# A change to a kernel

A Trainium2 kernel in raw Bass. Each change is traced through the code before it is run; then its result is given, and at the end why.

## The inputs

From the reference program:

~~~python
kernel_name = 'mk_sandwich_d1_jaxref_r4_2e5e98'
~~~

The reference program's inputs, by name, type and shape:

~~~text
L0_attn_hidden: float32 [8, 512, 256]
L0_attn_norm1_w: float32 [256]
L0_attn_norm2_w: float32 [256]
L0_attn_g_wq: float32 [256, 256]
L0_attn_g_kv_down: float32 [256, 64]
L0_attn_g_k_up: float32 [64, 64]
L0_attn_g_v_up: float32 [64, 64]
L0_attn_g_wo: float32 [256, 256]
L0_attn_l_wq: float32 [256, 256]
L0_attn_l_wk: float32 [256, 64]
L0_attn_l_wv: float32 [256, 64]
L0_attn_l_wo: float32 [256, 256]
L0_ffn_gate_w: float32 [256, 8]
L0_ffn_w1: float32 [8, 256, 1024]
L0_ffn_w2: float32 [8, 1024, 256]
L0_ffn_w3: float32 [8, 256, 1024]
~~~

## The kernel

This version passes the check below. Parts that the changes do not touch are left out, as marked.

~~~python
from contextlib import ExitStack
import concourse.bass as bass
from concourse import mybir
import numpy as np
F32 = mybir.dt.float32
F32R = mybir.dt.float32r
BF16 = mybir.dt.bfloat16
U32 = mybir.dt.uint32
I32 = mybir.dt.int32
ALU = mybir.AluOpType
ACT = mybir.ActivationFunctionType
AX = mybir.AxisListType
P = 128
B, S, D = 8, 512, 256
H, KVH, HD, LAT = 16, 4, 16, 64
WIN = 64
E, F = 8, 1024
TT = S // P
DH = D // P
# ... lines 20 to 22 left out
NTOK = B * S
MT = 256
REG = NTOK + MT
NTILES = 2 * NTOK // MT + E - 1
UNROLL = 3
SPARE = UNROLL + 1
ROWS = E * REG + SPARE * MT
XW = D + 4
WGT, TOKEN, SECOND = D, D + 2, D + 3
DUMP = NTOK
# ... lines 33 to 45 left out
ITEMS = ([(0, b) for b in range(4)] + [x for b in range(4, B) for x in ((1, b - 4), (0, b))]
         + [(1, b) for b in range(B - 4, B)])
NK = len(ITEMS)
ITEM = {item: k for k, item in enumerate(ITEMS)}
HALVES = range(-2, NK + 1)
# ... lines 51 to 56 left out
CHUNK0 = [sum(KVH * CPG[l] for l, _ in ITEMS[:k]) for k in range(NK + 1)]
def steps(k):
    return KVH * CPG[ITEMS[max(k, 0)][0] if k < NK else 1]
def after(k, s, kts):
    out = []
    for i in (k - 1, k):
        if 0 <= i < NK:
            l, past = ITEMS[i][0], s + (steps(i) if i < k else 0)
            for g in range(KVH):
# ... lines 66 to 70 left out
PARTS = (2, 0, 1)
WIDE = dict(norm=(1, 3, 4, 6), parts=(1, 2, 4), split=(2, 3, 5), out=(4, 6), turn=7, turned=8,
            project=(9, 11, 13, 15), rope=(10, 12, 14, 16), qk=(18, 19), x=15)
# ... lines 74 to 82 stand in the diff
        "f_turned0", "f_turned1", "logits", "picks", "ranks", "slots")
def tail_flow(b):
    k, n = 2 * b + 5, 2 * b + 6
    at = [(k, 0), (k, 7), (k, 8), (k, 9), (k, 10), (k, 12), (k, 13), (k, 14), (k, 14), (k, 15), (k, 17), (k, 17),
          (k, 18), (k, 18), (k, 19), (n, 0), (n + 1, 1), (n + 1, 3)]
    if b == 3:
        at[16:] = [(n + 1, 8), (n + 1, 9)]
    if b > 3:
        k, n = b + 9, b + 10
# ... lines 92 to 100 stand in the diff
    return [b for b in range(B) if TAILS[b][name] == (k, s)]
def bank_table():
    table, uses = {}, 0
# ... lines 104 to 107 left out
    for k in HALVES:
        at = places(k)
        for s in range(steps(k)):
            if k + 2 < NK and s == at["turn"]:
                for f in range(DH):
# ... lines 113 to 115 left out
            if 0 <= k - 1 < NK and s in at["out"]:
                use(("wo", k - 1, at["out"].index(s)))
            if k + 2 < NK and s in at["project"]:
                use(("project", k + 2, at["project"].index(s)))
            for f in range(DH):
                for b in tails_at(f"f_turn{f}", k, s):
                    use(("turn_f", b, f))
# ... lines 123 to 130 left out
def load_quarter(eng, A, dram, e, q):
# ... lines 132 to 137 left out
class Steps:
    def __init__(self, eng, sem, per_batch, b):
        self.eng, self.sem, self.per_batch = eng, sem, per_batch
        self.base, self.n = b * per_batch, 0
    def did(self, ins):
        ins.then_inc(self.sem, 1)
        self.n += 1
        assert self.n <= self.per_batch
        return ins
    def settle(self):
        self.eng.wait_ge(self.sem, self.base + self.n)
    def end(self):
        assert self.n == self.per_batch, (self.n, self.per_batch)
def spread(ap, dims):
    return bass.AP(ap.tensor, ap.offset, [list(ap.ap[0])] + dims)
def tile_table(nc, dve, A, sb, done):
# ... lines 154 to 169 left out
    steps = Steps(dve, done, 99, 0)
    def K(name):
        at, n = CONST[name]
        return const[:, at:at + n]
    def did(ins):
        steps.did(ins)
        steps.settle()
# ... lines 177 to 198 left out
    at = SURE * UNROLL
# ... lines 200 to 208 left out
def attend(nc, A, dram):
    with ExitStack() as ctx:
        def sb(name, shape, dt=F32):
            return ctx.enter_context(nc.sbuf_tensor(name, shape, dt))
        def pb(name, shape, dt=F32):
            return ctx.enter_context(nc.psum_tensor(name, shape, dt))
        def sem(name):
            return ctx.enter_context(nc.semaphore(name))
# ... lines 217 to 225 left out
        W = [sb(f"W{l}", [P, DH, NPROJ]) for l in range(2)]
        WO = [sb(f"WO{l}", [P, KVH // 2, D]) for l in range(2)]
        gate = sb("gate", [P, DH, E])
        normw = sb("normw", [P, 2, DH])
        down = sb("down", [P, DH, LAT])
        up = sb("up", [LAT, 2 * KVH * HD])
        downT = sb("downT", [LAT, DH, P])
        Hs = sb("Hs", [P, HRING, TT, D])
        xT = sb("xT", [P, DH, S])
# ... lines 235 to 237 left out
        SS = sb("SS", [P, TT, H + KVH])
        RL = sb("RL", [P, TT, H + KVH])
        RS = sb("RS", [P, TT, H + KVH])
        hl_q = sb("hl_q", [P, 2, 2, S], F32R)
        hl_k = sb("hl_k", [KVH * HD, 2, S], F32R)
        QS = A["QS"]
        KS = sb("KS", [P, KVH, 5, S], F32R)
        VA = [sb(f"VA{n}", [P, TT, KVH, 2 * HD]) for n in range(VRING)]
# ... lines 246 to 249 left out
        OT = [sb(f"OT{n}", [P, KVH // 2, S]) for n in range(2)]
        st = sb("st", [P, TT, 6])
        mv = sb("mv", [P, TT, 2])
        vv = sb("vv", [P, TT])
# ... lines 254 to 261 stand in the diff
        mv2 = sb("mv2", [P, TT, 2])
        lnv2 = sb("lnv2", [P, TT])
# ... lines 264 to 266 left out
        ix = sb("ix", [P, TT, 8], U32)
        ixf = sb("ixf", [P, TT, 2])
# ... lines 269 to 276 stand in the diff
        pad_i = sb("pad_i", [P, E], I32)
        base = sb("base", [P, E])
        SC = [pb(f"SC{n}", [P, 1024]) for n in range(2)]
# ... lines 280 to 282 left out
                   for n in range(2)]
        k_stack = [nc.dram_tensor(f"k_stack{n}", [KVH, 2, HD, 2, S], F32, kind="Internal").ap()
# ... lines 285 to 291 stand in the diff
        norm_v, tail_v, table_v = sem("norm_v"), sem("tail_v"), sem("table_v")
        var_ready = [sem(f"var_ready{l}") for l in two]
# ... lines 294 to 302 left out
        k_stacked = [sem(f"k_stacked{g}") for g in range(KVH)]
        q_stacked = [sem(f"q_stacked{g}") for g in range(KVH)]
        scored, exped, pv_done = sem("scored"), sem("exped"), sem("pv_done")
# ... lines 306 to 312 stand in the diff
        weights_v, weights_exp = sem("weights_v"), sem("weights_exp")
        pads_ready, counts_ready = sem("pads_ready"), sem("counts_ready")
        block = ctx.enter_context(nc.Block())
        BANK = bank_table()
        def filled(key):
            n, at = BANK[key]
            return pr_full[n], at + 1
# ... lines 320 to 329 left out
        def release(ins, key):
            ins.then_inc(pr_freed[BANK[key][0]], 1)
        def bank(key):
            return PR[BANK[key][0]]
        @block.sync
        def _(sp):
            def load_x(b):
                if b >= HRING:
                    sp.wait_ge(ff_ready, b - HRING + 1)
                sp.dma_start(Hs[:, b % HRING, :, :], dram["x"][b * S:(b + 1) * S, :].rearrange("(t p) n -> p t n", p=P)
                             ).then_inc(x_in[b % HRING], 16)
            load_x(0)
            sp.dma_start(const[:, :], dram["const"]).then_inc(A["const_in"], 16)
            for l, w in enumerate(("norm1_w", "norm2_w")):
                sp.dma_start(normw[:, l, :], dram[w].rearrange("(a p) -> p a", p=P),
                             allow_slow_non_contiguous=True).then_inc(nw_in, 16)
            sp.dma_start(down[:, :, :], dram["g_kv_down"].rearrange("(a p) n -> p a n", p=P)).then_inc(ups_in, 16)
            sp.dma_start(up[:, 0:KVH * HD], dram["g_k_up"]).then_inc(ups_in, 16)
            sp.dma_start(up[:, KVH * HD:], dram["g_v_up"]).then_inc(ups_in, 16)
            sp.dma_start(W[0][:, :, 0:D], dram["g_wq"].rearrange("(a p) n -> p a n", p=P)).then_inc(wts_in, 16)
            for w, at in (("l_wq", 0), ("l_wk", D), ("l_wv", NQK)):
                v = dram[w].rearrange("(a p) n -> p a n", p=P)
                sp.dma_start(W[1][:, :, at:at + v.shape[2]], v).then_inc(wts_in, 16)
            sp.dma_start(gate[:, :, :], dram["gate_w"].rearrange("(a p) n -> p a n", p=P)).then_inc(wts_in, 16)
            for l, w in enumerate(("g_wo", "l_wo")):
                v = dram[w].rearrange("(m two h d) n -> h two d m n", two=2, h=HPG, d=HD)
                for h in range(HPG):
                    for n in range(2):
                        row = 32 * h + HD * n
# ... lines 359 to 364 stand in the diff
                sp.wait_ge(*freed(("parts", k, n)))
                for part in two:
# ... lines 367 to 373 left out
            def restack(k):
                r = k % 2
                if k >= 2:
                    for g in range(KVH):
# ... lines 378 to 381 left out
            def load_stacks(k, g):
# ... lines 383 to 387 left out
                sp.dma_start(KS[row:row + 64, g, first:first + 3, :].bitcast(F32),
                             bass.AP(ks.tensor, ks.offset, [[S, 4 * HD], [0, 3], [1, S]])).then_inc(k_stacked[g], 16)
                sp.wait_ge(unstacked[g // 2], 32 * (k + 1))
                q = q_stack[r][g // 2, 0, 0, HPG * (g % 2)]
                sp.dma_start(QS[row:row + 64, g, :].bitcast(F32),
                             bass.AP(q.tensor, q.offset, [[2 * HPG * S, 2 * HD], [0, 2], [1, HPG * S]])
                             ).then_inc(q_stacked[g], 16)
            def half(k):
                at = places(k)
                for s in range(steps(k)):
                    if s == 0 and 0 < k < NK:
                        load_stacks(k, KVH - 1)
                    if s == 0 and k == NK:
                        sp.wait_ge(scored, CHUNK0[NK])
                        for q in range(NQ):
                            load_quarter(sp, A, dram, 0, q)
                    for b in tails_at("load", k, s):
                        if b > 0:
                            sp.wait_ge(x1_out, b * 16)
                            sp.wait_ge(f_ready, b)
                        sp.dma_start(Xres[:, :, :], dram["x"][b * S:(b + 1) * S, :].rearrange("(t p) n -> p t n", p=P)
                                     ).then_inc(xres_in, 16)
                    if s == at["split"][2] and 0 <= k + 1 < NK:
# ... lines 411 to 420 left out
                    if 0 <= k < NK - 1:
                        for g in range(KVH - 1):
                            if s == max(CPG[ITEMS[k][0]] * (g + 1) + 1, at["split"][2]):
                                load_stacks(k + 1, g)
                    for b in tails_at("store", k, s):
                        sp.wait_ge(x1_ready, b + 1)
                        sp.dma_start(dram["x1"][b * S:(b + 1) * S, :].rearrange("(t p) n -> p t n", p=P),
# ... lines 428 to 447 stand in the diff
                other = sp.value_load(A["fresh_i"][0:1, 0:1], min_val=0, max_val=1)
                with sp.If(other):
# ... lines 450 to 456 stand in the diff
            nc.gpsimd.memset(pads[:, :, SECOND], -1.0).then_inc(pads_set, 1)
            pool.wait_ge(A["const_in"], 16)
            nc.gpsimd.tensor_copy(pads[:, :, TOKEN], K("dump")).then_inc(pads_set, 1)
            for va in VA:
                nc.gpsimd.memset(va[:, :, :, :], 1.0).then_inc(setup_g, 1)
            for g in range(KVH):
# ... lines 463 to 465 left out
                pool.wait_ge(pads_set, 3)
                pool.wait_ge(setup_g, VRING + 2 * g + 1)
                nc.gpsimd.tensor_copy(KS[row:row + 64, g, 1:, :].rearrange("p v (t k) -> p v t k", t=TT),
                                      spread(const[row:row + 64, at:at + 1], [[P, 4], [0, TT], [1, P]])
                                      ).then_inc(setup_g, 1)
            def half(k):
                at = places(k)
                for s in range(steps(k)):
                    if k + 2 < NK and s in at["rope"]:
                        t = at["rope"].index(s)
                        pool.wait_ge(*freed(("project", k + 2, t)))
                        nc.gpsimd.tensor_tensor(R[:, t, :], R[:, t, :], T2[:, t % 2, :], ALU.add
                                                ).then_inc(rot_ready, 1)
                    for b in tails_at("slots", k, s):
                        pool.wait_ge(slots_ready, b + 1)
                        for t in range(TT):
# ... lines 482 to 489 stand in the diff
        def _(pe):
            mm, tr = nc.tensor.matmul, nc.tensor.transpose
            pe.wait_ge(A["const_in"], 16)
            pe.wait_ge(ups_in, 48)
            for a in range(DH):
                tr(PR[a][0:LAT, 0:P], down[:, a, :], ident).then_inc(setup_pe, 1)
            pe.wait_ge(setup_v, 1)
            for a in range(DH):
                mm(PR[2][:, P * a:P * (a + 1)], downT[:, a, :], up[:, :], start=True, stop=True
                   ).then_inc(setup_pe, 1)
            def block_of(k, g, out, at, stride, kt, off, version):
                q = QS[:, g, kt * P + off:kt * P + off + 1]
                return mm(spread(out[:, at:at + 1], [[stride, HPG], [1, 64]]), KS[:, g, version, kt * P:(kt + 1) * P],
                          spread(q, [[S, HPG], [1, 64]]), start=True, stop=True)
            def full_tile(k, g, out, kt, j):
                q = QS[:, g, j * P:j * P + 1]
                return mm(out, KS[:, g, 0, kt * P:(kt + 1) * P], spread(q, [[S, HPG], [1, P]]),
                          start=True, stop=True)
            def score_chunk(k, i):
# ... lines 509 to 518 left out
                bank = [SC[c % 2][:, 512 * n:512 * (n + 1)] for n in two]
# ... lines 520 to 605 left out
            def turn_f(b, f):
                key = ("turn_f", b, f)
                pe.wait_ge(f_ready, b + 1)
# ... lines 609 to 612 left out
            def logits(b):
                key = ("logits", b)
                for f in range(DH):
                    pe.wait_ge(*freed(("turn_f", b, f)))
# ... lines 617 to 633 left out
            def half(k):
                at = places(k)
                for s in range(steps(k)):
                    units = after(k, s, range(TT))
                    if s == 0 and 0 < k < NK and ITEMS[k][0] > ITEMS[k - 1][0]:
                        pv_unit(*units.pop(0))
                    if 0 <= k < NK and s % 2 == 0:
# ... lines 641 to 644 left out
                    if k + 2 < NK and s == at["turn"]:
                        for f in range(DH):
# ... lines 647 to 649 left out
                    if 0 <= k - 1 < NK and s in at["out"]:
                        project_out(k - 1, at["out"].index(s))
                    if k + 2 < NK and s in at["project"]:
                        project(k + 2, at["project"].index(s))
                    for f in range(DH):
                        for b in tails_at(f"f_turn{f}", k, s):
                            turn_f(b, f)
# ... lines 657 to 660 left out
            for k in HALVES:
                half(k)
        @block.scalar
# ... lines 664 to 672 stand in the diff
            def weights_free(k, g, i):
                l, before = ITEMS[k][0], 4 * (4 * k + g - 1)
                if k == 0 and g == 0:
# ... lines 676 to 682 left out
            def exp_chunk(k, i):
# ... lines 684 to 688 left out
                def exp(bank, at, n, gap, per):
                    src = [[per, HPG], [512, n], [1, per]] if n > 1 else [[per, HPG], [1, per]]
                    dst = [[PW, HPG], [gap, n], [1, per]] if n > 1 else [[PW, HPG], [1, per]]
                    return nc.scalar.activation(spread(probs[:, 0, at:at + 1], dst),
                                                spread(SC[c % 2][:, 512 * bank:512 * bank + 1], src), ACT.Exp, scale=SCALE)
# ... lines 694 to 711 left out
            def split_parts(k, i, n):
# ... lines 713 to 715 left out
                act.wait_ge(*filled(key))
                o = hl_q[:, n, 0, :] if n < 2 else hl_k[:, 0, :]
                pr = bank(key)
                nc.scalar.activation(o, pr[:, :] if n < 2 else pr[0:KVH * HD, :], ACT.Copy).then_inc(hi_done, 1)
            def values(k, t):
# ... lines 721 to 728 left out
                act.wait_ge(*filled(key))
                pr, scale = bank(key), rr1[:, k % 2, t:t + 1]
                nc.scalar.activation(VA[k % VRING][:, t, :, 0:HD], pr[:, NQK:NPROJ].rearrange("p (g d) -> p g d", g=KVH),
                                     ACT.Copy, scale=scale)
# ... lines 733 to 735 left out
            def half(k):
                at = places(k)
                for s in range(steps(k)):
                    if 0 <= k < NK:
                        exp_chunk(k, s)
                    if k + 2 < NK and s == at["turned"]:
                        for f in range(DH if at is not WIDE else 1):
# ... lines 743 to 748 stand in the diff
                        l, b = ITEMS[k + 2]
                        r = rr1[:, k % 2, :]
# ... lines 751 to 759 left out
                        if s in at["rope"]:
                            values(k + 2, at["rope"].index(s))
# ... lines 762 to 773 stand in the diff
                        last.then_inc(ff_ready, 1)
                    for b in tails_at("rstd1", k, s):
                        tail_rsqrt(2 * b + 2)
                    for b in tails_at("ranks", k, s):
# ... lines 778 to 788 stand in the diff
            v.memset(eps_ln[:, :], EPS_LN).then_inc(A["eps_set"], 1)
            v.memset(eps_rms[:, :], EPS_RMS).then_inc(A["eps_set"], 1)
            ns = Steps(dve, norm_v, 1 << 20, 0)
            ts = Steps(dve, tail_v, 1 << 20, 0)
            def stats(src, s, mid, out):
# ... lines 794 to 796 left out
                s.settle()
# ... lines 798 to 800 left out
            def norm_stats(k):
# ... lines 802 to 809 left out
                ns.settle()
                ns.did(v.tensor_tensor(vv[:, :], mv[:, :, 0], mv[:, :, 0], ALU.mult))
                ns.settle()
                v.tensor_tensor(vv[:, :], vv[:, :], mv[:, :, 1], ALU.add).then_inc(var_ready[1], 1)
            def layer_norm_h(b):
                dve.wait_ge(rstd_ready[0], 2 * b + 1)
                ns.did(v.tensor_tensor(vv[:, :], mv[:, :, 1], rr0[:, :], ALU.mult))
                for t in range(TT):
                    h = Hs[:, b % HRING, t, :]
                    last = v.tensor_scalar(h, h, mv[:, t, 0:1], rr0[:, t:t + 1], ALU.subtract, ALU.mult)
                last.then_inc(h_ready, 1)
                ns.settle()
                v.tensor_tensor(vv[:, :], vv[:, :], rr0[:, :], ALU.mult).then_inc(var_ready[0], 1)
            norm_stats(0)
            dve.wait_ge(A["const_in"], 16)
# ... lines 825 to 829 left out
            dve.wait_ge(setup_pe, DH)
# ... lines 831 to 835 left out
            dve.wait_ge(setup_pe, 2 * DH)
# ... lines 837 to 858 left out
            def qk_norm(k):
                dve.wait_ge(qk_rstd, k + 1)
                for t in range(TT):
                    dve.wait_ge(rot_ready, 4 * k + t + 1)
                    r = R[:, t, :].rearrange("p (h d) -> p h d", d=HD)
                    v.scalar_tensor_tensor(r, r, rr1[:, k % 2, t:t + 1], spread(RS[:, t, 0:1], [[1, H + KVH], [0, HD]]),
                                           ALU.mult, ALU.mult).then_inc(qk_ready, 1)
# ... lines 866 to 871 left out
            def normalise(k, g):
# ... lines 873 to 880 left out
                v.reciprocal(inv[:, :], blocks[:, :, HD]).then_inc(sums_inv, 1)
# ... lines 882 to 884 left out
                v.tensor_tensor(filled_, blocks[:, :, 0:HD], spread(inv[:, 0:1], [[1, S // 32], [0, HD]]),
                                ALU.mult).then_inc(scaled, 1)
# ... lines 887 to 889 left out
            def residual(k, u):
                b, key = ITEMS[k][1], ("wo", k, u)
                dve.wait_ge(*filled(key))
                h = Hs[:, b % HRING, 2 * u:2 * u + 2, :]
                release(v.tensor_tensor(h, h, bank(key)[:, :].rearrange("p (t n) -> p t n", t=2), ALU.add), key)
            def tail_1(b):
                for u in two:
                    dve.wait_ge(*freed(("wo", ITEM[(1, b)], u)))
                stats(Hs[:, b % HRING, :, :], ts, st2, mv2).then_inc(var2_ready, 1)
            def tail_2(b):
                dve.wait_ge(rstd2_ready, 2 * b + 1)
                v.scalar_tensor_tensor(bias2[:, :], mv2[:, :, 0], -1.0, rr2[:, :], ALU.mult, ALU.mult
                                       ).then_inc(shifted, 1)
            def tail_x1(b):
                dve.wait_ge(xres_in, 16 * (b + 1))
                dve.wait_ge(ff_ready, b + 1)
                v.tensor_tensor(Xres[:, :, :], Xres[:, :, :], Ff[:, b % 2, :, 0:D], ALU.add).then_inc(x1_ready, 1)
            def tail_stats(b):
                dve.wait_ge(x1_ready, b + 1)
                stats(Xres, ts, st2, mv2).then_inc(var2_ready, 1)
            def tail_3(b):
                dve.wait_ge(rstd2_ready, 2 * b + 2)
                for t in range(TT):
                    last = v.tensor_scalar(Ff[:, b % 2, t, 0:D], Xres[:, t, :], mv2[:, t, 0:1], rr2[:, t:t + 1],
# ... lines 914 to 919 stand in the diff
            def tail_5(b):
                key = ("logits", b)
                dve.wait_ge(*filled(key))
                release(v.tensor_copy(lg[:, :, :], bank(key)[:, 0:TT * E].rearrange("p (t e) -> p t e", t=TT)), key)
# ... lines 924 to 926 left out
                ts.did(last)
                ts.settle()
                for t in range(TT):
                    last = v.max_index(ix[:, t, :], mx[:, t, :], lg[:, t, :])
                ts.did(last)
                ts.settle()
                v.tensor_tensor(diff[:, :], mx[:, :, 1], mx[:, :, 0], ALU.subtract).then_inc(weights_v, 1)
                ts.did(v.tensor_copy(ixf[:, :, :], ix[:, :, 0:2]))
                ts.settle()
                for n in range(2):
                    last = v.tensor_tensor(oh[:, n, :, :], spread(K("expert"), [[0, TT], [1, E]]),
                                           spread(ixf[:, 0, n:n + 1], [[2, TT], [0, E]]), ALU.is_equal)
                ts.did(last)
# ... lines 940 to 945 stand in the diff
                ts.did(v.tensor_tensor(pos[:, :, :], pr[:, 0:TT * E].rearrange("p (t e) -> p t e", t=TT),
                                       spread(base[:, 0:1], [[0, TT], [1, E]]), ALU.add))
                ts.settle()
                release(v.tensor_tensor(base[:, :], base[:, :], pr[:, TT * E:(TT + 1) * E], ALU.add), key)
                for n in range(2):
                    last = v.tensor_tensor(oh[:, n, :, :], oh[:, n, :, :], pos[:, :, :], ALU.mult)
                ts.did(last)
                ts.settle()
                for n in range(2):
# ... lines 955 to 973 stand in the diff
                    for i, g, _ in after(k, s, (TT - 1,)):
                        normalise(i, g)
                    if k + 2 < NK and s == at["turned"]:
                        if at is WIDE:
                            key = ("turn", k + 2, 1)
                            dve.wait_ge(*filled(key))
                            release(v.tensor_copy(xT[:, 1, :], bank(key)[:, :]), key)
                    for i in parts_at("split", k, s):
                        low_part(k + 1, i, PARTS[i])
                    if 0 <= k - 1 < NK and s in at["out"]:
                        residual(k - 1, at["out"].index(s))
                    if k + 2 < NK:
# ... lines 986 to 1000 left out
            v.tensor_copy(pad_i[:, :], base[:, :]).then_inc(pads_ready, 1)
            v.tensor_tensor(counts[:, :], base[:, :], K("region"), ALU.subtract).then_inc(counts_ready, 1)
# ... lines 1003 to 1005 left out
def experts(nc, A, dram):
    with ExitStack() as ctx:
        def sb(name, shape, dt=F32):
            return ctx.enter_context(nc.sbuf_tensor(name, shape, dt))
        def pb(name, shape, dt=F32):
            return ctx.enter_context(nc.psum_tensor(name, shape, dt))
        def sem(name):
            return ctx.enter_context(nc.semaphore(name))
# ... lines 1014 to 1032 left out
        ys = sb("ysb", [P, UNROLL, MT // P, D])
# ... lines 1034 to 1047 left out
        def tiles(eng, tile):
# ... lines 1049 to 1053 left out
            with eng.Fori(SURE, NTILES // UNROLL) as r:
                live = eng.value_load(live_i[0:1, bass.ds(r * UNROLL, 1)], min_val=0, max_val=1)
# ... lines 1056 to 1058 left out
            r = eng.value_load(round_i[0:1, 0:1], min_val=SURE - 1, max_val=NTILES // UNROLL - 1)
            return r * UNROLL + UNROLL - 1, r
        def where_fresh(eng, j, work, otherwise):
            fresh = eng.value_load(fresh_i[0:1, bass.ds(j, 1)], min_val=0, max_val=1)
# ... lines 1063 to 1071 left out
        def _(sp):
            def load_weights(j):
                for q in range(NQ):
                    sp.wait_ge(w_lo, NQ * (j - 1) + q + 1)
                    sp.sem_inc(passed, 1)
                    def load():
                        e = sp.value_load(expert_i[0:1, bass.ds(j, 1)], min_val=0, max_val=E - 1)
                        load_quarter(sp, A, dram, e, q)
                    where_fresh(sp, j, load, lambda: sp.sem_inc(raw_in[q], 48))
            def load_x(j, r, s):
                if not (isinstance(r, int) and r == 0):
                    sp.wait_ge(x_psum, j - UNROLL + 1)
                    sp.wait_ge(dest_ready, j - UNROLL + 1)
                sp.sem_inc(passed, 1)
# ... lines 1086 to 1094 stand in the diff
                ahead = (s + 2) % UNROLL
                load_x(j + 2, r if s == 0 else r + 1, ahead)
                load_weights(j + 1)
# ... lines 1098 to 1104 left out
        def _(pool):
            def tile(j, r, s):
# ... lines 1107 to 1111 left out
                for m in range(MT // P):
                    nc.gpsimd.indirect_dma_start(
                        dram["ys"], bass.IndirectOffsetOnAxis(ap=dest_u[:, s, m:m + 1], axis=0), ys[:, s, m, :], None,
                        compute_op=ALU.add
                    ).then_inc(y_out[s], 16)
            pool.wait_ge(A["zeroed"], 16)
# ... lines 1118 to 1122 left out
        def _(pe):
# ... lines 1124 to 1133 left out
            def first(j, s, f):
# ... lines 1135 to 1141 left out
                for i, (hi, lo) in enumerate(((hi1, lo1), (hi3, lo3))):
                    out = HB[k][:, i * MT:(i + 1) * MT]
                    for a in range(DH):
                        for p, (w, x) in enumerate(((hi, hx), (hi, lx), (lo, hx))):
                            last = mm(out, w[:, a, c], x[:, s, a, :], start=(a == 0 and p == 0),
                                      stop=(a == DH - 1 and p == 2))
# ... lines 1148 to 1170 left out
            j, _ = tiles(pe, tile)
            for f in range(FC - LP, FC):
                second(j, UNROLL - 1, f)
# ... lines 1174 to 1180 stand in the diff
                    if not (isinstance(j, int) and j == 0):
                        act.wait_ge(l2_done, FC * (j - 1) + 2 * q + 2)
                    for raw, hi, _ in quarter(q):
                        last = nc.scalar.activation(hi, raw, ACT.Copy)
# ... lines 1185 to 1192 left out
            def x_high(j, s):
                act.wait_ge(x_psum, j + 1)
                nc.scalar.activation(hx[:, s, :, :], XB[:, :].rearrange("p (a n) -> p a n", a=DH), ACT.Copy
                                     ).then_inc(x_hi, 1)
            def evacuate(j, r, s):
# ... lines 1198 to 1201 left out
                for m in range(MT // P):
                    last = nc.scalar.activation(ys[:, s, m, :], YB[s][:, m, :], ACT.Copy, scale=wsel[:, s, m:m + 1])
# ... lines 1204 to 1207 left out
            def tile(j, r, s):
                for f in range(FC):
# ... lines 1210 to 1216 left out
                    nc.scalar.activation(gate_s[:, k, :], HB[k][:, 0:MT], ACT.Silu).then_inc(silu_done, 1)
# ... lines 1218 to 1224 left out
        def _(dve):
# ... lines 1226 to 1239 left out
            def x_low(j, s):
                dve.wait_ge(x_hi, j + 1)
                v.tensor_tensor(lx[:, s, :, :], XB[:, :].rearrange("p (a n) -> p a n", a=DH),
                                hx[:, s, :, :].bitcast(F32), ALU.subtract).then_inc(x_lo, 1)
            def places(j, r, s):
# ... lines 1245 to 1247 left out
                steps = Steps(dve, dest_v, 3, j)
# ... lines 1249 to 1254 left out
                v.tensor_copy(dest_u[:, s, :], xg[:, s, :, TOKEN]).then_inc(dest_ready, 1)
# ... lines 1256 to 1259 left out
            def tile(j, r, s):
                for f in range(FC):
# ... lines 1262 to 1268 left out
                    v.tensor_tensor(prod[:, k, :], gate_s[:, k, :], HB[k][:, MT:2 * MT], ALU.mult).then_inc(gated, 1)
# ... lines 1270 to 1278 left out
def combine(nc, A, dram):
    with ExitStack() as ctx:
        def sb(name, shape, dt=F32):
            return ctx.enter_context(nc.sbuf_tensor(name, shape, dt))
        def sem(name):
            return ctx.enter_context(nc.semaphore(name))
# ... lines 1285 to 1309 left out
        def _(act):
# ... lines 1311 to 1340 left out
            for n in range(RB):
                act.wait_ge(out_done[n], 16 * (B // RB))
        @block.vector
        def _(dve):
# ... lines 1345 to 1357 left out
            for b in range(B):
# ... lines 1359 to 1363 left out
                s.settle()
# ... lines 1365 to 1371 left out
            shifts(B - 1)
            add_x1(B - 2)
            add_x1(B - 1)
def sandwich(nc, dram, out):
    for name, rows, cols in (("x1", NTOK, D), ("xs", ROWS, XW), ("ys", DUMP + MT, D)):
        dram[name] = nc.dram_tensor(name, [rows, cols], F32, kind="Internal").ap()
    dram["out"] = out
    with ExitStack() as ctx:
        def sb(name, shape, dt=F32):
            return ctx.enter_context(nc.sbuf_tensor(name, shape, dt))
        with nc.sbuf_tensor("QS", [P, KVH, HPG * S], F32R) as QS:
            pass
        raw = sb("raw", [P, KVH, HPG * S])
        A = {"const": sb("const", [P, NCONST]), "eps_ln": sb("eps_ln", [P, 1]), "eps_rms": sb("eps_rms", [P, 1]),
             "counts": sb("counts", [P, E]), "own_f": sb("own_f", [P, NT1, MT // P]),
             "row_i": sb("row_i", [P, NT1], I32),
             "expert_i": sb("expert_i", [P, NT1], I32),
# ... lines 1389 to 1398 stand in the diff
        for n, w in enumerate(("w1", "w3", "w2")):
            A["raw_" + w] = raw[:, n, :].rearrange("p (a n) -> p a n", n=D if w == "w2" else F)
        attend(nc, A, dram)
        A["x1"], A["x1_in"] = sb("x1s", [P, B * TT, D]), ctx.enter_context(nc.semaphore("x1_in"))
        experts(nc, A, dram)
        combine(nc, A, dram)
def constants():
    c = np.zeros((P, NCONST), np.float32)
    def put(name, x):
        at, n = CONST[name]
# ... lines 1409 to 1413 left out
    key = r[None, :]
    for name, at, window in (("maskB0", 64, S), ("maskA", 0, S), ("maskB1", 64, WIN), ("maskC", 128, WIN)):
# ... lines 1416 to 1425 left out
    put("region", np.arange(E)[None, :] * REG)
# ... lines 1427 to 1432 left out
def kernel(**inputs):
# ... lines 1434 to 1445 left out
    dram = {n: nc.dram_tensor(f"in_{n}", a.shape, F32, kind="ExternalInput").ap() for n, a in arrays.items()}
# ... lines 1447 to 1450 left out
~~~

## The check

Each version is built for the chip and then run in the instruction-level simulator with its race detector on. The run must end, and the outputs must be finite and agree with the reference within bounds. A version can fail by a data race, a semaphore race, a deadlock, NaN or inf, wrong values, a read of memory that it has not written, or a refusal by the build. The simulator fills memory that was never written with NaN and refuses most reads of bytes that still belong to an earlier tile.

## Change 1, to the kernel above

~~~diff
--- before.py
+++ after.py
@@ -74,9 +74,10 @@
 NARROW = dict(norm=(2, 4, 2, 4), parts=(0, 0, 1), split=(1, 1, 2), turn=2, turned=3,
               project=(4, 5, 6, 7), rope=(5, 6, 7, 8), out=(9, 10), qk=(10, 10), x=-1)
 ENDING = dict(NARROW, out=(2, 4))
+LAST_OUT = dict(NARROW, out=(2, 3))
 XLOADS = {-1: 3, 0: 4, 1: 5, 5: 6, 7: 7}
 def places(k):
-    return WIDE if steps(k) == 20 else NARROW if k <= 12 else ENDING
+    return WIDE if steps(k) == 20 else NARROW if k <= 12 else ENDING if k < NK else LAST_OUT
 def parts_at(name, k, s):
     return [i for i, at in enumerate(places(k)[name]) if at == s and 0 <= k + 1 < NK]
 FLOW = ("load", "stats0", "rstd0", "shift", "ff", "x1", "stats1", "store", "rstd1", "f", "f_turn0", "f_turn1",
@@ -92,9 +93,10 @@
         at = [(k, 0), (k, 5), (k, 6), (k, 7), (k, 7), (k, 8), (k, 9), (k, 10), (k, 10), (k, 11), (n, 1), (n, 1),
               (n, 2), (n, 2), (n, 3), (n, 4), (n, 6), (n, 8)]
     if n == NK:
-        at[14:] = [(n, 3), (n, 4), (n, 4), (n, 4)]
+        at[5:] = [(k, 10), (k, 11), (k, 11), (n, 0), (n, 0), (n, 4), (n, 4), (n, 4), (n, 4), (n, 5), (n, 5), (n, 5),
+                  (n, 6)]
     if k == NK:
-        at = [(k, s) for s in (5, 5, 5, 5, 5, 5, 5, 6, 6, 6, 7, 7, 7, 7, 8, 8, 10, 10)]
+        at = [(k, s) for s in (1, 4, 5, 5, 5, 6, 6, 7, 6, 7, 7, 7, 7, 7, 8, 8, 8, 9)]
     return dict(zip(FLOW, at))
 TAILS = [tail_flow(b) for b in range(B)]
 def tails_at(name, k, s):
@@ -254,8 +256,7 @@
         lnv = sb("lnv", [P, TT])
         rr0 = sb("rr0", [P, TT])
         rr1 = sb("rr1", [P, 2, TT])
-        Xres = sb("Xres", [P, TT, D])
-        Ff = sb("Ff", [P, 2, TT, XW])
+        Xres, Ff, slot_u, pads = (A[n] for n in ("Xres", "Ff", "slot_u", "pads"))
         bias2 = sb("bias2", [P, TT])
         FT = sb("FT", [P, DH, S])
         st2 = sb("st2", [P, TT, 6])
@@ -269,8 +270,6 @@
         oh = sb("oh", [P, 2, TT, E])
         ohb = sb("ohb", [P, TT, E], BF16)
         pos = sb("pos", [P, TT, E])
-        slot_u = sb("slot_u", [P, TT * 2], U32)
-        pads = sb("pads", [P, MT // P, XW])
         diff, expd, den = (sb(n, [P, TT]) for n in ("diff", "expd", "den"))
         token2 = sb("token2", [P, TT])
         slot_f = sb("slot_f", [P, TT, 2])
@@ -285,7 +284,7 @@
                    for n in range(2)]
         two = range(2)
         wts_in, wo_in = sem("wts_in"), sem("wo_in")
-        pads_set, pads_filled, spare_filled = sem("pads_set"), sem("pads_filled"), sem("spare_filled")
+        pads_set, pads_filled, spare_filled = sem("pads_set"), A["pads_filled"], A["spare_filled"]
         ups_in, nw_in = sem("ups_in"), sem("nw_in")
         setup_v, setup_g, setup_a, setup_pe = sem("setup_v"), sem("setup_g"), sem("setup_a"), sem("setup_pe")
         x_in = [sem(f"x_in{n}") for n in range(HRING)]
@@ -306,7 +305,7 @@
         op_read, sums_inv, scaled, ot_done = sem("op_read"), sem("sums_inv"), sem("scaled"), sem("ot_done")
         xres_in = sem("xres_in")
         var2_ready, ln2_done, rstd2_ready = sem("var2_ready"), sem("ln2_done"), sem("rstd2_ready")
-        x1_ready, x1_out, f_ready = sem("x1_ready"), sem("x1_out"), sem("f_ready")
+        x1_ready, x1_out, f_ready = sem("x1_ready"), A["x1_out"], sem("f_ready")
         shifted, ff_ready = sem("shifted"), sem("ff_ready")
         picks_ready = sem("picks_ready")
         slots_ready, scattered = sem("slots_ready"), A["scattered"]
@@ -359,6 +358,13 @@
                         sp.dma_start(WO[l][row:row + HD, :, :], v[h, n]).then_inc(wo_in, 16)
             load_x(1)
             load_x(2)
+            sp.wait_ge(pads_set, 3)
+            sp.dma_start(dram["ys"].rearrange("(p m) n -> p m n", p=P), spread(pads[:, 0, 0:1], [[0, (DUMP + MT) // P], [1, D]])
+                         ).then_inc(A["zeroed"], 16)
+            for m in range(SPARE):
+                at = E * REG + m * MT
+                sp.dma_start(dram["xs"][at:at + MT, :].rearrange("(m p) n -> p m n", p=P), pads[:, :, :]
+                             ).then_inc(spare_filled, 16)
             def restack_part(k, i):
                 r, n = k % 2, PARTS[i]
                 sp.wait_ge(hi_done, 3 * k + i + 1)
@@ -428,20 +434,11 @@
                                      Xres[:, :, :]).then_inc(x1_out, 16)
             for k in HALVES:
                 half(k)
-            sp.wait_ge(pads_set, 3)
-            sp.dma_start(dram["ys"].rearrange("(p m) n -> p m n", p=P), spread(pads[:, 0, 0:1], [[0, (DUMP + MT) // P], [1, D]])
-                         ).then_inc(A["zeroed"], 16)
-            for m in range(SPARE):
-                at = E * REG + m * MT
-                sp.dma_start(dram["xs"][at:at + MT, :].rearrange("(m p) n -> p m n", p=P), pads[:, :, :]
-                             ).then_inc(spare_filled, 16)
             sp.wait_ge(pads_ready, 1)
-            for e in range(E):
+            for e in range(0, E, 2):
                 at = sp.value_load(pad_i[0:1, e:e + 1], min_val=0, max_val=ROWS - MT)
                 sp.dma_start(dram["xs"][bass.ds(at, MT), :].rearrange("(m p) n -> p m n", p=P), pads[:, :, :]
                              ).then_inc(pads_filled, 16)
-            sp.wait_ge(x1_out, 16 * B)
-            sp.wait_ge(spare_filled, 16 * SPARE)
             sp.wait_ge(A["table_ready"], 1)
             for q in range(NQ):
                 sp.wait_ge(A["raw_in"][q], 48)
@@ -450,7 +447,6 @@
                     load_quarter(sp, A, dram, sp.value_load(A["expert_i"][0:1, 0:1], min_val=0, max_val=E - 1), q)
                 with sp.Else():
                     sp.sem_inc(A["raw_in"][q], 48)
-            sp.wait_ge(pads_filled, 16 * E)
         @block.gpsimd
         def _(pool):
             nc.gpsimd.memset(pads[:, :, 0:TOKEN], 0.0).then_inc(pads_set, 1)
@@ -482,8 +478,8 @@
                             for n in range(2):
                                 c = 2 * t + n
                                 nc.gpsimd.indirect_dma_start(
-                                    dram["xs"], bass.IndirectOffsetOnAxis(ap=slot_u[:, c:c + 1], axis=0),
-                                    Ff[:, b % 2, t, :], None).then_inc(scattered, 16)
+                                    dram["xs"], bass.IndirectOffsetOnAxis(ap=slot_u[:, b % 2, c:c + 1], axis=0),
+                                    Ff[:, b % 2, t, :], None).then_inc(scattered[b % 2], 16)
             for k in HALVES:
                 half(k)
         @block.tensor
@@ -664,9 +660,9 @@
         def _(act):
             act.wait_ge(A["eps_set"], 2)
             nc.scalar.preload_act_table_set("natural_log_exp_and_others")
-            act.wait_ge(A["const_in"], 16)
-            for g in range(KVH):
+            def twin_rows(g):
                 row = 64 - 64 * (g % 2)
+                act.wait_ge(A["const_in"], 16)
                 nc.scalar.activation(QS[row:row + 64, g, :].rearrange("p (n i) -> p n i", i=64),
                                      spread(const[row:row + 64, CONST["ident"][0] + row:CONST["ident"][0] + row + 1],
                                             [[0, HPG * S // 64], [1, 64]]), ACT.Copy).then_inc(setup_a, 1)
@@ -743,6 +739,9 @@
                             key = ("turn", k + 2, f)
                             act.wait_ge(*filled(key))
                             release(nc.scalar.activation(xT[:, f, :], bank(key)[:, :], ACT.Copy), key)
+                        if k < 0:
+                            for g in ((0, 1) if k == -2 else (3,)):
+                                twin_rows(g)
                     for i in parts_at("split", k, s):
                         split_parts(k + 1, i, PARTS[i])
                     if k + 2 < NK:
@@ -762,12 +761,14 @@
                         if s == at["qk"][0]:
                             rsqrt(RS[:, :, :], RL[:, :, :], SS[:, :, :], eps_rms[:, :], 1.0 / HD,
                                   summed, 4 * (k + 3), qk_ln, k + 3, qk_rstd)
+                            if k == -2:
+                                twin_rows(2)
                     for b in tails_at("rstd0", k, s):
                         tail_rsqrt(2 * b + 1)
                     for b in tails_at("ff", k, s):
                         act.wait_ge(shifted, b + 1)
                         if b > 1:
-                            act.wait_ge(scattered, 16 * 2 * TT * (b - 1))
+                            act.wait_ge(scattered[b % 2], 16 * 2 * TT * (b // 2))
                         for t in range(TT):
                             last = nc.scalar.activation(Ff[:, b % 2, t, 0:D], Hs[:, b % HRING, t, :], ACT.Identity,
                                                         scale=rr2[:, t:t + 1], bias=bias2[:, t:t + 1])
@@ -778,11 +779,18 @@
                         act.wait_ge(weights_v, b + 1)
                         nc.scalar.activation(expd[:, :], diff[:, :], ACT.Exp).then_inc(weights_exp, 1)
                     for b in tails_at("f_turned0", k, s):
-                        key = ("turn_f", b, 0)
-                        act.wait_ge(*filled(key))
-                        release(nc.scalar.activation(FT[:, 0, :], bank(key)[:, :], ACT.Copy), key)
+                        for f in range(DH if b == B - 2 else 1):
+                            key = ("turn_f", b, f)
+                            act.wait_ge(*filled(key))
+                            release(nc.scalar.activation(FT[:, f, :], bank(key)[:, :], ACT.Copy), key)
             for k in HALVES:
                 half(k)
+            nc.scalar.preload_act_table(ACT.Silu)
+            act.wait_ge(pads_ready, 1)
+            for e in range(1, E, 2):
+                at = act.value_load(pad_i[0:1, e:e + 1], min_val=0, max_val=ROWS - MT)
+                act.dma_start(dram["xs"][bass.ds(at, MT), :].rearrange("(m p) n -> p m n", p=P), pads[:, :, :]
+                              ).then_inc(pads_filled, 16)
         @block.vector
         def _(dve):
             v = nc.vector
@@ -914,6 +922,8 @@
                                            ALU.subtract, ALU.mult)
                 last.then_inc(f_ready, 1)
             def tail_4(b):
+                if b == B - 2:
+                    return
                 key = ("turn_f", b, 1)
                 dve.wait_ge(*filled(key))
                 release(v.tensor_copy(FT[:, 1, :], bank(key)[:, :]), key)
@@ -940,6 +950,13 @@
                 ts.settle()
                 v.tensor_tensor(ohb[:, :, :], oh[:, 0, :, :], oh[:, 1, :, :], ALU.add).then_inc(picks_ready, 1)
             def tail_6(b):
+                v.tensor_copy(Ff[:, b % 2, :, TOKEN], token2[:, :])
+                dve.wait_ge(weights_exp, b + 1)
+                ts.did(v.tensor_scalar(den[:, :], expd[:, :], 1.0, None, ALU.add))
+                ts.settle()
+                ts.did(v.reciprocal(Ff[:, b % 2, :, WGT], den[:, :]))
+                ts.settle()
+                ts.did(v.scalar_tensor_tensor(Ff[:, b % 2, :, WGT + 1], expd[:, :], 1.0, Ff[:, b % 2, :, WGT], ALU.subtract, ALU.mult))
                 key = ("ranks", b)
                 pr = bank(key)
                 dve.wait_ge(*filled(key))
@@ -955,19 +972,12 @@
                     last = v.tensor_reduce(slot_f[:, :, n], oh[:, n, :, :], AX.X, ALU.add)
                 ts.did(last)
                 ts.settle()
-                v.tensor_copy(Ff[:, b % 2, :, TOKEN], token2[:, :])
                 ts.did(v.tensor_copy(Ff[:, b % 2, :, SECOND], slot_f[:, :, 1]))
-                dve.wait_ge(weights_exp, b + 1)
-                ts.did(v.tensor_scalar(den[:, :], expd[:, :], 1.0, None, ALU.add))
-                ts.settle()
-                ts.did(v.reciprocal(Ff[:, b % 2, :, WGT], den[:, :]))
-                ts.settle()
-                ts.did(v.scalar_tensor_tensor(Ff[:, b % 2, :, WGT + 1], expd[:, :], 1.0, Ff[:, b % 2, :, WGT], ALU.subtract, ALU.mult))
-                if b > 0:
-                    dve.wait_ge(scattered, 16 * 2 * TT * b)
+                if b > 1:
+                    dve.wait_ge(scattered[b % 2], 16 * 2 * TT * (b // 2))
                 ts.settle()
                 ts.did(v.tensor_scalar(token2[:, :], token2[:, :], float(S), None, ALU.add))
-                v.tensor_copy(slot_u[:, :], slot_f[:, :, :].rearrange("p t k -> p (t k)")).then_inc(slots_ready, 1)
+                v.tensor_copy(slot_u[:, b % 2, :], slot_f[:, :, :].rearrange("p t k -> p (t k)")).then_inc(slots_ready, 1)
             def half(k):
                 at = places(k)
                 for s in range(steps(k)):
@@ -1086,9 +1096,13 @@
                 at = sp.value_load(row_i[0:1, bass.ds(j, 1)], min_val=0, max_val=ROWS - MT)
                 sp.dma_start(xg[:, s, :, :], dram["xs"][bass.ds(at, MT), :].rearrange("(m p) n -> p m n", p=P)
                              ).then_inc(x_in[s], 16)
-            sp.wait_ge(A["scattered"], 16 * 2 * TT * B)
+            sp.wait_ge(A["spare_filled"], 16 * SPARE)
+            for n in range(2):
+                sp.wait_ge(A["scattered"][n], 16 * 2 * TT * (B // 2))
+            sp.wait_ge(A["pads_filled"], 16 * E)
             load_x(0, 0, 0)
             load_x(1, 0, 1)
+            sp.wait_ge(A["x1_out"], 16 * B)
             sp.dma_start(A["x1"][:, :, :].rearrange("p (b t) n -> p b (t n)", t=TT),
                          dram["x1"].rearrange("(b p t) n -> p b (t n)", p=P, t=TT)).then_inc(x1_in, 16)
             def tile(j, r, s):
@@ -1174,7 +1188,6 @@
         SPLIT = {4: (0, 1), 6: (1, 1), 0: (2, 0), 2: (3, 0)}
         @block.scalar
         def _(act):
-            nc.scalar.preload_act_table(ACT.Silu)
             def split(j, q):
                 def high():
                     act.wait_ge(raw_in[q], 48 * (j + 2))
@@ -1389,10 +1402,15 @@
              "fresh_i": sb("fresh_i", [P, NT1], I32),
              "live_i": sb("live_i", [P, NT1], I32),
              "round_i": sb("round_i", [P, 1], I32),
+             "Xres": sb("Xres", [P, TT, D]), "Ff": sb("Ff", [P, 2, TT, XW]),
+             "slot_u": sb("slot_u", [P, 2, TT * 2], U32), "pads": sb("pads", [P, MT // P, XW]),
+             "pads_filled": ctx.enter_context(nc.semaphore("pads_filled")),
+             "spare_filled": ctx.enter_context(nc.semaphore("spare_filled")),
+             "x1_out": ctx.enter_context(nc.semaphore("x1_out")),
              "table_ready": ctx.enter_context(nc.semaphore("table_ready")),
              "QS": QS,
              "raw_in": [ctx.enter_context(nc.semaphore(f"raw_in{q}")) for q in range(NQ)],
-             "scattered": ctx.enter_context(nc.semaphore("scattered")),
+             "scattered": [ctx.enter_context(nc.semaphore(f"scattered{n}")) for n in range(2)],
              "zeroed": ctx.enter_context(nc.semaphore("zeroed")),
              "const_in": ctx.enter_context(nc.semaphore("const_in")),
              "eps_set": ctx.enter_context(nc.semaphore("eps_set"))}
~~~

### Trace

1. Hunks in order.
- LAST_OUT gives k = NK out=(2, 3).
- tail_flow is rewritten for b=6 and b=7.
- Xres, Ff, slot_u (now [P, 2, 8]) and pads move into A. So do pads_filled, spare_filled and x1_out.
- SP zero and spare DMAs move ahead of the halves. Its pad DMAs cover even e only, and three waits leave.
- The scatter uses slot_u[:, b % 2] and scattered[b % 2].
- ACT: twin_rows is deferred to k=-2 and k=-1; the ff wait is per parity; FT f=1 for b=6 moves from DVE to ACT; the Silu preload and odd-e pad DMAs follow the halves.
- DVE tail_4 returns early for b=6, and tail_6 writes weights first.
- The experts phase gains the waits and loses its preload.

2. Item table. ITEMS has 16 entries, NK=16, and items 12 to 15 are (1,4) to (1,7). For b=6, k=15 and n=16. For b=7, k=16. `at[5:]` must supply 18-5 = 13 pairs; the list has 3+2+4+3+1 = 13. The b=7 tuple has 18. The last step used in half 15 is (15,11). The narrow table reaches rope step 10 and the old flow already used (k,11), so 12 steps exist.

3. Half 16, outputs. Residuals for item 15 now run at steps 2 and 3, and `tail_1(7)` at step 4 waits `freed(("wo", 15, u))`. DVE's own residual calls release these in earlier steps, so no self-deadlock arises. Is u=1 at step 3 too early? In residual, u picks token tiles 2u and 2u+1, while normalise(k, g) scales a whole group after tile TT-1. The contraction over heads therefore needs all groups for u=0 as well, and u=0 already stood at step 2.

4. Half 16, b=6. f is at step 0: `tail_3(6)` waits rstd2_ready 14, given by ACT's rstd1(6) at (16,0), fed by stats at (15,11). SP at (16,1) waits x1_out 112 (store at (15,11)) and f_ready 7. Both come from earlier steps. PE turns at step 4 need f_ready 7. ACT's printed order puts "ranks" before "f_turned0", but for b=6 these are steps 5 and 4, for b=7 steps 8 and 7, so neither inverts.

5. Step 5 mixes batches. ACT runs rstd0(7), ff(7), then the exp of ranks(6). ff(7) waits `shifted, b + 1` = 8, from DVE's tail_2(7) at step 5. DVE's tail_6(6) at step 6 waits `weights_exp` 7, which ACT gives after ff(7). DVE calls shift at step 5, before slots at step 6, so this closes; the reverse would be a cycle. Likewise at step 7 tail_3(7) must precede tail_4(7), which waits for a PE turn needing f_ready 8. The dispatch is in left-out lines 986 to 1000. The old flow had stats0, shift, x1 and stats1 of b=7 all in step 5, and picks and slots of b=6 in one step, which forces FLOW order within each of those groups. No inversion is shown, though the pair at step 7 is not proven.

6. PE at step 5 has logits(6) and ranks(6) together, and likewise b=7 at step 8. Ranks need picks_ready, which needs logits. PE's later lines 657 to 660 are not printed; the table uses the same FLOW names. No cycle is visible. Banks come from bank_table, regenerated from the same schedule.

7. Scatter parity. Eight DMAs of 16 give 128 per batch. ff(2) waits scattered[0] at 128: batch 0. ff(5) waits scattered[1] at 256: batches 1 and 3. ff(7) waits 384: 1, 3, 5. Could batch b's own increments meet the wait? They are issued after slots_ready b+1, which depends on ff(b), so no. The slot_u[b % 2] overwrite in tail_6 waits the same number. The final waits are 512 on each, four batches.

8. tail_6 now writes Ff TOKEN and WGT before any scattered wait of its own, while the last DVE wait, in tail_6(b-1), covers only b-3. Does batch b-2's scatter still read Ff[b % 2]? ACT's ff(b) waited for that scatter and then raised ff_ready, and `dve.wait_ge(ff_ready, b + 1)` in tail_x1(b) precedes tail_6(b) on DVE. That wait closes it. Inside tail_6, den, WGT and WGT+1 have a settle between each dependent pair. SECOND is then written, and a settle precedes slots_ready. The token2 rewrite follows a settle which comes after the TOKEN read in the queue. expd is next written only after the next weights_v.

9. FT for b=6. ACT waits `filled` for f=0 and f=1 and releases both; logits waits `freed` for both keys, which count per bank whatever engine increments. PE's turn for b=6 follows logits(5), and the Trainium skill's TensorE page says matmuls complete in program order, so FT[:, 1] is no longer being read. DVE's b=7 copy follows logits(6) the same way. tail_4(6) returning removes exactly one release.

10. Early DMAs. SP waits pads_set 3. Pool's pads writes open its printed stream and need only const_in, loaded earlier on SP. ys reads pads columns 0 to D, zeroed by memset 0:TOKEN. Spare rows start at E*REG, outside every expert region.

11. Pad fills: SP e=0,2,4,6 and ACT e=1,3,5,7 make 8 × 16 = 128 = 16*E on pads_filled. Both wait pads_ready 1. Regions differ by REG, and count ≤ NTOK leaves MT rows. ACT is an HWDGE issuer by the skill's DMA page, so the instruction is legal.

12. Removed end waits: in-flight pad, spare and x1 DMAs read pads and Xres. Xres, Ff, slot_u and pads now live in A through experts and combine, with their semaphores. The experts SP waits spare_filled, both scattered and pads_filled before load_x(0), and x1_out 128 before reading x1. Each read of xs and x1 is thus covered by a full count.

13. twin_rows: k=-2 step 8 gives g=0, 1; step 18 gives g=2; k=-1 step 8 gives g=3. Order and total match the old four increments. The printed PE prologue, up to score_chunk, has no setup_a wait that would block the turn ACT needs; the consumers are in left-out lines. Halves -2 and -1 precede any scoring. The rows are the other 64 from those load_stacks writes.

14. Space: Xres 4096 + Ff 8320 + slot_u 64 + pads 2080 bytes now persist, about 14.2 KiB more in experts and combine. Their totals cannot be formed from the printed lines. Attend itself grows by 32 bytes.

15. Silu is preloaded after the last attention activation, and the ACT instructions after it are waits, loads and DMAs; Copy, by the skill's ScalarE page, is in every set.

16. Weighing: no printed line shows a fault. The riskiest new access is the early Ff column write, closed by ff_ready in tail_x1. The residual danger is a hang at step 7 of half 16 through unseen dispatch order, and less so experts space. The forecast is a pass.

Verdict before the run: it passes the check (chance of passing: 80 in 100).

### Result

The version passed the check.

## Why change 1 passed

A near version failed with a semaphore race:

~~~text
SemaphoreRace: Activation (I-6351) waits for semaphore $108 scattered >= 128, which can be met by Pool (I-1096) (incremented it to 16), Pool (I-1099) (incremented it to 32), Pool (I-1102) (incremented it to 48), Pool (I-1105) (incremented it to 64), Pool (I-1108) (incremented it to 80), Pool (I-1111) (incremented it to 96), Pool (I-1114) (incremented it to 112), Pool (I-1117) (incremented it to 128) and also by Pool (I-1137) (incremented it to 144), Pool (I-1140) (incremented it to 160), Pool (I-1143) (incremented it to 176), Pool (I-1146) (incremented it to 192), Pool (I-1149) (incremented it to 208), Pool (I-1152) (incremented it to 224), Pool (I-1155) (incremented it to 240), Pool (I-1158 [cut]
~~~

From that version to this one:

~~~diff
--- before.py
+++ after.py
@@ -480,5 +480,5 @@
                                 nc.gpsimd.indirect_dma_start(
                                     dram["xs"], bass.IndirectOffsetOnAxis(ap=slot_u[:, b % 2, c:c + 1], axis=0),
-                                    Ff[:, b % 2, t, :], None).then_inc(scattered, 16)
+                                    Ff[:, b % 2, t, :], None).then_inc(scattered[b % 2], 16)
             for k in HALVES:
                 half(k)
@@ -769,5 +769,5 @@
                         act.wait_ge(shifted, b + 1)
                         if b > 1:
-                            act.wait_ge(scattered, 16 * 2 * TT * (b - 1))
+                            act.wait_ge(scattered[b % 2], 16 * 2 * TT * (b // 2))
                         for t in range(TT):
                             last = nc.scalar.activation(Ff[:, b % 2, t, 0:D], Hs[:, b % HRING, t, :], ACT.Identity,
@@ -975,5 +975,5 @@
                 ts.did(v.tensor_copy(Ff[:, b % 2, :, SECOND], slot_f[:, :, 1]))
                 if b > 1:
-                    dve.wait_ge(scattered, 16 * 2 * TT * (b - 1))
+                    dve.wait_ge(scattered[b % 2], 16 * 2 * TT * (b // 2))
                 ts.settle()
                 ts.did(v.tensor_scalar(token2[:, :], token2[:, :], float(S), None, ALU.add))
@@ -1098,5 +1098,6 @@
                              ).then_inc(x_in[s], 16)
             sp.wait_ge(A["spare_filled"], 16 * SPARE)
-            sp.wait_ge(A["scattered"], 16 * 2 * TT * B)
+            for n in range(2):
+                sp.wait_ge(A["scattered"][n], 16 * 2 * TT * (B // 2))
             sp.wait_ge(A["pads_filled"], 16 * E)
             load_x(0, 0, 0)
@@ -1410,5 +1411,5 @@
              "QS": QS,
              "raw_in": [ctx.enter_context(nc.semaphore(f"raw_in{q}")) for q in range(NQ)],
-             "scattered": ctx.enter_context(nc.semaphore("scattered")),
+             "scattered": [ctx.enter_context(nc.semaphore(f"scattered{n}")) for n in range(2)],
              "zeroed": ctx.enter_context(nc.semaphore("zeroed")),
              "const_in": ctx.enter_context(nc.semaphore("const_in")),
~~~

The change gives `slot_u` two halves, so DVE in tail_6(b) no longer waits for batch b-1's scatters before writing new slots; scatters of two batches can be in flight together. That is where counting could break. `then_inc(scattered[b % 2], 16)` with `act.wait_ge(scattered[b % 2], 16 * 2 * TT * (b // 2))` keeps it sound. Each batch adds 2*TT = 8 increments of 16, or 128. ff(2) waits `scattered[0]` >= 128, which only batch 0 can supply: batch 2's scatters need its slots, which follow ff(2). ff(7) waits `scattered[1]` >= 384 for batches 1, 3 and 5.

The near version had one `scattered`. Its message shows a wait for >= 128 that the first eight Pool increments (16 to 128) can meet, and also later ones (144 to 256 by the list's pattern, cut): likely batch 1's, against ff(2). A count of 128 could then mix both batches while a batch 0 scatter still reads `Ff`. The DMA page of the Trainium skill states the rule: DMAs in flight sharing a semaphore can fill each other's count, so use one per in-flight slot.

The kernel before the change had a single semaphore, but DVE's `dve.wait_ge(scattered, 16 * 2 * TT * b)` let batch b's slots out only after all earlier batches' scatters.

On a chip. No chip run of this version is shown, and a pass in the simulator leaves that open.

The trace in hindsight. Step 7 decided it: it asks whether batch b's own increments can meet the wait, and counts 128, 256, 384 and 512 per parity. It does not name the other parity's increments, which the near version's message shows to be the hazard, but taking the counts per semaphore excludes them. Step 8 closes the early `Ff` column writes through ff_ready.

One detail is false: step 2 says the narrow table reaches rope step 10, but `NARROW` has `rope=(5, 6, 7, 8)`, and it is `out` and `qk` that reach 10. Its conclusion of 12 steps stands on the old flow's use of (k, 11). 

Step 5's ordering doubt and step 6 rest on left-out dispatch lines; the pass shows no deadlock there. Step 13's consumers and step 14's space total are also unseen; the build accepted the space.

To carry over. When a second buffer lets DMAs of two batches be in flight together, check that each wait's count can come only from the batches it names; a semaphore per buffer parity does this here.
